# A change to a kernel

A Trainium2 kernel in Tile for eight cores. Each change is traced through the code before it is run; then its result is given, and at the end why.

## The inputs

From the reference program:

~~~python
kernel_name = 'mk_xattn_seq_d2_seqx_r2_ea539b'
~~~

The reference program's inputs, by name, type and shape, before any split over the cores:

~~~text
x: bfloat16 [4, 1024, 512]
ctx_768: bfloat16 [4, 1024, 384]
L0_xattn_Wq: bfloat16 [512, 1024]
L0_xattn_Wk: bfloat16 [384, 1024]
L0_xattn_Wv: bfloat16 [384, 1024]
L0_xattn_Wo: bfloat16 [1024, 512]
L0_xattn_bo: bfloat16 [512]
L0_xattn_gamma: bfloat16 [512]
L0_xattn_beta: bfloat16 [512]
L1_xattn_norm_w: bfloat16 [512]
L1_xattn_wq: bfloat16 [512, 512]
L1_xattn_wkv: bfloat16 [384, 1024]
L1_xattn_wout: bfloat16 [512, 512]
~~~

## The kernel

This version passes the check below.

~~~python
import ml_dtypes
import numpy as np
from collections import deque
from contextlib import ExitStack
from concourse import bass, mybir
from concourse.libnrt import PhysicalAddress, logical_to_physical_core_id
from concourse.kernels.custom_comms.operand import get_peer_info
F32 = mybir.dt.float32
BF = mybir.dt.bfloat16
ALU = mybir.AluOpType
ACTF = mybir.ActivationFunctionType
AX = mybir.AxisListType
ET = mybir.EngineType
P = 128
SHIFT = 30.0
GROUPS = [list(range(8))]
def input_shard_spec():
    return {
        "x": (("core_a", "core_b"), "hbm", None),
        "ctx_768": (("core_a", "core_b"), "hbm", None),
    }
def _rope_tables():
    inv_freq = 1.0 / 10000.0 ** (np.arange(0, 32, 2, dtype=np.float32) / 32)
    t = np.arange(1024, dtype=np.float32)
    fr = np.einsum("i,j->ij", t, inv_freq).astype(np.float32)
    c, s = np.cos(fr), np.sin(fr)
    return np.ascontiguousarray(np.concatenate([c, c, -s, s], axis=-1).astype(ml_dtypes.bfloat16))
def _phys(arm, rank):
    base = arm.logical - arm.logical % 8
    phys = logical_to_physical_core_id(base + rank, arm.node_id_4)
    return PhysicalAddress.from_phys(phys, node_id=arm.node_id_4)
def _peer(arm, sender, rank):
    return get_peer_info(sender, _phys(arm, rank))
def kernel(tc, ins, outs):
    nc = tc.nc
    out = outs[0]
    pid = nc.sync.partition_id()
    half = pid % 2
    x_d = ins["x"].rearrange("a t d -> (a t) d")
    ctx_d = ins["ctx_768"].rearrange("a t d -> (a t) d")
    rope = nc.inline_tensor(_rope_tables(), name="rope_tab")
    ident_d = nc.inline_tensor(np.eye(128).astype(ml_dtypes.bfloat16), name="ident_tab")
    with ExitStack() as es:
        sb = es.enter_context(tc.tile_pool(name="sb", bufs=1))
        wk2 = es.enter_context(tc.tile_pool(name="wk2", bufs=2))
        pP = es.enter_context(tc.tile_pool(name="pP", bufs=6))
        psS = es.enter_context(tc.psum_pool(name="psS", bufs=3))
        psA = es.enter_context(tc.psum_pool(name="psA", bufs=1))
        psM = es.enter_context(tc.psum_pool(name="psM", bufs=1))
        mhalf = sb.tile([P, 16], F32, name="mhalf")
        nc.gpsimd.memset(mhalf[:], -0.5)
        ident = sb.tile([P, P], BF, name="ident")
        gb = sb.tile([P, 8], F32, name="gb")
        gam, bet = gb[:, 0:4], gb[:, 4:8]
        nw = sb.tile([P, 4], F32, name="nw")
        bo = sb.tile([P, 512], BF, name="bo")
        x_sb = sb.tile([P, 4, 512], BF, name="x_sb")
        ctx_sb = sb.tile([P, 4, 384], BF, name="ctx_sb")
        wk_sb = sb.tile([P, 3, 1024], BF, name="wk_sb")
        wq_sb = sb.tile([P, 4, 1024], BF, name="wq_sb", tag="wq")
        wv_sb = sb.tile([P, 3, 1024], BF, name="wv_sb")
        wo_sb = sb.tile([P, 8, 512], BF, name="wo_sb")
        w1q_sb = sb.tile([P, 4, 512], BF, name="w1q_sb")
        w1kv_sb = sb.tile([P, 3, 1024], BF, name="w1kv_sb")
        w1o_sb = sb.tile([P, 4, 512], BF, name="w1o_sb")
        rtab = sb.tile([P, 4, 4, 16], BF, name="rtab")
        x_r = x_d[:, :].rearrange("(n p) d -> p n d", p=P)
        ctx_r = ctx_d[:, :].rearrange("(n p) d -> p n d", p=P)
        wk_r = ins["L0_xattn_Wk"].rearrange("(k p) n -> p k n", p=P)
        wq_r = ins["L0_xattn_Wq"].rearrange("(k p) n -> p k n", p=P)
        wv_r = ins["L0_xattn_Wv"].rearrange("(k p) n -> p k n", p=P)
        small = sb.tile([P, 12], BF, name="small")
        nc.sync.dma_start(x_sb[:, 0:2, :], x_r[:, 0:2, :])
        nc.scalar.dma_start(ident[:], ident_d[:, :])
        nc.scalar.dma_start(ctx_sb[:], ctx_r)
        with nc.allow_non_contiguous_dma(reason="small"):
            nc.sync.dma_start(small[:, 0:4], ins["L0_xattn_gamma"].rearrange("(k p) -> p k", p=P))
            nc.sync.dma_start(small[:, 4:8], ins["L0_xattn_beta"].rearrange("(k p) -> p k", p=P))
        nc.sync.dma_start(wk_sb[:, :, 0:256], wk_r[:, :, 0:256])
        nc.scalar.dma_start(wq_sb[:, :, 0:256], wq_r[:, :, 0:256])
        nc.sync.dma_start(wv_sb[:, :, 0:512], wv_r[:, :, 0:512])
        nc.sync.dma_start(wk_sb[:, :, 256:1024], wk_r[:, :, 256:1024])
        nc.sync.dma_start(wq_sb[:, :, 256:1024], wq_r[:, :, 256:1024])
        nc.sync.dma_start(x_sb[:, 2:4, :], x_r[:, 2:4, :])
        nc.sync.dma_start(wv_sb[:, :, 512:1024], wv_r[:, :, 512:1024])
        with nc.allow_non_contiguous_dma(reason="small"):
            nc.sync.dma_start(small[:, 8:12], ins["L1_xattn_norm_w"].rearrange("(k p) -> p k", p=P))
        nc.sync.dma_start(bo[:], ins["L0_xattn_bo"].rearrange("(o n) -> o n", o=1).broadcast_to([P, 512]))
        nc.sync.dma_start(rtab[:].rearrange("p n a b -> p n (a b)"),
                          rope[bass.ds(half * 512, 512), :].rearrange("(n p) c -> p n c", p=P))
        nc.sync.dma_start(w1kv_sb[:], ins["L1_xattn_wkv"].rearrange("(k p) n -> p k n", p=P))
        nc.sync.dma_start(wo_sb[:], ins["L0_xattn_Wo"].rearrange("(k p) n -> p k n", p=P))
        nc.sync.dma_start(w1q_sb[:], ins["L1_xattn_wq"].rearrange("(k p) n -> p k n", p=P))
        nc.sync.dma_start(w1o_sb[:], ins["L1_xattn_wout"].rearrange("(k p) n -> p k n", p=P))
        KN, VN = 4 * 512, 4 * 8 * 65
        ctxT = sb.tile([P, 3, 512], BF, name="ctxT")
        hT = sb.tile([P, 4, 512], BF, name="hT", tag="hT")
        KVo = [sb.tile([P, KN + VN], BF, name=f"KVo{g}") for g in range(2)]
        KVr = [sb.tile([P, KN + VN], BF, name=f"KVr{g}") for g in range(2)]
        QT = sb.tile([P, 8, 512], BF, name="QT")
        part = sb.tile([P, 8, 260], F32, name="part", tag="part")
        O = sb.tile([P, 4, 1024], BF, name="O", tag="O")
        OT = sb.tile([P, 8, 512], BF, name="OT", tag="OT")
        x1 = sb.tile([P, 4, 512], F32, name="x1")
        K1N, V1N = 4 * 512, 4 * 16 * 33
        KV1o = sb.tile([P, K1N + V1N], BF, name="KV1o")
        KV1r = sb.tile([P, K1N + V1N], BF, name="KV1r")
        Q1z = sb.tile([P, 4, 4, 2, 128], BF, name="Q1z")
        q1t = sb.tile([P, 4, 2, 512], BF, name="q1t")
        k1n = sb.tile([P, 4, 512], BF, name="k1n", tag="k1n")
        R0 = sb.tile([P, 16, 4], F32, name="R0")
        R1 = sb.tile([P, 4, 16], F32, name="R1")
        def kt_ap(t, g, p4):
            return t[g][:, p4 * 512:(p4 + 1) * 512]
        def v_ap(t, g):
            return t[g][:, KN:KN + VN].rearrange("p (k h d) -> p k h d", k=4, d=65)
        def v1_ap(t):
            return t[:, K1N:K1N + V1N].rearrange("p (k h d) -> p k h d", k=4, d=33)
        for g in range(2):
            nc.vector.memset(v_ap(KVo, g)[:, :, :, 64:65], 1.0)
        nc.vector.memset(v1_ap(KV1o)[:, :, :, 32:33], 1.0)
        def ring(name, shape, dt):
            return psS.tile(shape, dt, name=name, tag="S")
        def mbank(name, shape, dt):
            return psM.tile(shape, dt, name=name, tag="M")
        def ecopy(eng, dst, src):
            if eng == "a":
                nc.scalar.copy(dst, src)
            else:
                nc.vector.tensor_copy(dst, src)
        st = sb.tile([P, 4, 6], F32, name="st")
        mv = sb.tile([P, 4, 2], F32, name="mv")
        rstd = sb.tile([P, 4], F32, name="rstd")
        xh = sb.tile([P, 4, 512], BF, name="xh", tag="xh")
        def layernorm(b):
            for n in (2 * b, 2 * b + 1):
                nc.vector.bn_stats(st[:, n, :], x_sb[:, n, :])
                nc.vector.bn_aggr(mv[:, n, :], st[:, n, :])
            sl = slice(2 * b, 2 * b + 2)
            nc.vector.tensor_scalar(rstd[:, sl], mv[:, sl, 1], 1e-5, None, ALU.add)
            nc.gpsimd.tensor_tensor(rstd[:, sl], rstd[:, sl], mhalf[:, 0:2], ALU.pow)
            for n in (2 * b, 2 * b + 1):
                nc.vector.tensor_scalar(xh[:, n, :], x_sb[:, n, :], mv[:, n, 0:1], rstd[:, n:n + 1],
                                        ALU.subtract, ALU.mult)
        man = tc.manual_schedule(engines={ET.PE, ET.Activation, ET.DVE, ET.Pool})
        man.__enter__()
        layernorm(0)
        nc.gpsimd.tensor_copy(gb[:], small[:, 0:8])
        CYC = 0.52
        def t_ctx():
            pa = ring("tp", [P, 1024], BF)
            pb = ring("tp", [P, 512], BF)
            for k in range(3):
                for n in range(4):
                    t, c = (pa, k * 4 + n) if k < 2 else (pb, n)
                    nc.tensor.transpose(t[:, c * P:(c + 1) * P], ctx_sb[:, n, k * P:(k + 1) * P], ident[:])
            nc.scalar.copy(ctxT[:, 0:2, :].rearrange("p k c -> p (k c)"), pa[:])
            return lambda: nc.vector.tensor_copy(ctxT[:, 2, :], pb[:])
        def t_h(b, al=mbank):
            ps = al("tp", [P, 1024], BF)
            for k in range(4):
                for n in range(2):
                    nc.tensor.transpose(ps[:, (k * 2 + n) * P:(k * 2 + n + 1) * P],
                                        xh[:, 2 * b + n, k * P:(k + 1) * P], ident[:])
            for k in range(4):
                nc.vector.tensor_scalar(hT[:, k, b * 256:(b + 1) * 256], ps[:, k * 256:(k + 1) * 256],
                                        gam[:, k:k + 1], bet[:, k:k + 1], ALU.mult, ALU.add)
            yield CYC
        def q_proj(b, p0, np_, e, al=mbank):
            ps = al("qp", [P, np_, 256], F32)
            for i in range(np_):
                p = p0 + i
                for k in range(4):
                    nc.tensor.matmul(ps[:, i, :], lhsT=wq_sb[:, k, p * P:(p + 1) * P],
                                     rhs=hT[:, k, b * 256:(b + 1) * 256], start=(k == 0), stop=(k == 3))
                if i < np_ - 1:
                    yield CYC
            ecopy(e, QT[:, p0:p0 + np_, b * 256:(b + 1) * 256], ps[:])
            yield CYC
        def k_proj(p0, np_, e, al=mbank):
            ps = al("kp", [P, np_, 512], F32)
            for i in range(np_):
                p = p0 + i
                for k in range(3):
                    nc.tensor.matmul(ps[:, i, :], lhsT=wk_sb[:, k, p * P:(p + 1) * P],
                                     rhs=ctxT[:, k, :], start=(k == 0), stop=(k == 2))
                if i < np_ - 1:
                    yield 0.8
            o = (p0 % 4) * 512
            ecopy(e, KVo[p0 // 4][:, o:o + 512 * np_], ps[:].rearrange("p a c -> p (a c)"))
            yield 0.8
        def v_proj(kt0, g, e):
            ps = ring("vp", [P, 2, 512], F32)
            for i in range(2):
                kt = kt0 + i
                for k in range(3):
                    nc.tensor.matmul(ps[:, i, :], lhsT=ctxT[:, k, kt * P:(kt + 1) * P],
                                     rhs=wv_sb[:, k, g * 512:(g + 1) * 512], start=(k == 0), stop=(k == 2))
                if i == 0:
                    yield 0.8
            ecopy(e, v_ap(KVo, g)[:, kt0:kt0 + 2, :, 0:64], ps[:].rearrange("p a (h d) -> p a h d", d=64))
            yield 0.8
        def ot_tr(b, g):
            ps = mbank("otp", [P, 4, 256], BF)
            for i in range(4):
                p = 4 * g + i
                for n in range(2):
                    nc.tensor.transpose(ps[:, i, n * P:(n + 1) * P], O[:, 2 * b + n, p * P:(p + 1) * P], ident[:])
            nc.vector.tensor_copy(OT[:, 4 * g:4 * g + 4, b * 256:(b + 1) * 256], ps[:])
            yield CYC
        rst = sb.tile([P, 4, 6], F32, name="rst")
        rmv = sb.tile([P, 4, 2], F32, name="rmv")
        rr = sb.tile([P, 4], F32, name="rr")
        xn = sb.tile([P, 4, 512], BF, name="xn", tag="xh")
        xnT = sb.tile([P, 4, 512], BF, name="xnT")
        def wo_proj(q):
            ps = mbank("wo", [P, 512], F32)
            for p in range(8):
                nc.tensor.matmul(ps[:], lhsT=OT[:, p, q * P:(q + 1) * P], rhs=wo_sb[:, p, :],
                                 start=(p == 0), stop=(p == 7))
                if p % 2 and p < 7:
                    yield CYC
            nc.vector.scalar_tensor_tensor(x1[:, q, :], ps[:], 0.125, x1[:, q, :], ALU.mult, ALU.add)
            def post():
                nc.vector.bn_stats(rst[:, q, :], x1[:, q, :])
                nc.vector.bn_aggr(rmv[:, q, :], rst[:, q, :])
                yield
                nc.vector.scalar_tensor_tensor(rr[:, q:q + 1], rmv[:, q, 0:1], rmv[:, q, 0:1], rmv[:, q, 1:2],
                                               ALU.mult, ALU.add)
                nc.vector.tensor_scalar(rr[:, q:q + 1], rr[:, q:q + 1], 1e-5, None, ALU.add)
                nc.gpsimd.tensor_tensor(rr[:, q:q + 1], rr[:, q:q + 1], mhalf[:, 0:1], ALU.pow)
                yield
                nc.vector.tensor_scalar(xn[:, q, :], x1[:, q, :], rr[:, q:q + 1], None, ALU.mult)
            vq.append(post())
            yield CYC
        def xn_tr(q):
            flush()
            ps = mbank("tp", [P, 512], BF)
            for k in range(4):
                nc.tensor.transpose(ps[:, k * P:(k + 1) * P], xn[:, q, k * P:(k + 1) * P], ident[:])
            nc.vector.tensor_copy(xnT[:, :, q * P:(q + 1) * P], ps[:].rearrange("p (k c) -> p k c", k=4))
            yield CYC / 2
        vq = deque()
        def flush():
            while vq:
                for _ in vq.popleft():
                    pass
        def rope_norm(raw, tab, write, qscale):
            t1 = wk2.tile([P, 512], BF, name="t1", tag="t1")
            t2 = wk2.tile([P, 512], BF, name="t2", tag="t2")
            ss = wk2.tile([P, 16], F32, name="ss", tag="ss")
            rnb = wk2.tile([P, 16], BF, name="rnb", tag="rnb")
            r4 = raw[:].rearrange("p (h a d) -> p h a d", a=2, d=16)
            o4 = t2[:].rearrange("p (h a d) -> p h a d", a=2, d=16)
            cosb = tab[:, 0:2, :].rearrange("p a d -> p (a d)").unsqueeze(1).broadcast_to([P, 16, 32])
            nsb = tab[:, 2, :].unsqueeze(1).broadcast_to([P, 16, 16])
            psb = tab[:, 3, :].unsqueeze(1).broadcast_to([P, 16, 16])
            nc.vector.tensor_tensor(t1[:].rearrange("p (h d) -> p h d", d=32),
                                    raw[:].rearrange("p (h d) -> p h d", d=32), cosb, ALU.mult)
            nc.vector.tensor_tensor(o4[:, :, 0, :], r4[:, :, 1, :], nsb, ALU.mult)
            nc.vector.tensor_tensor(o4[:, :, 1, :], r4[:, :, 0, :], psb, ALU.mult)
            yield
            nc.vector.tensor_tensor(t1[:], t1[:], t2[:], ALU.add)
            nc.vector.tensor_tensor(t2[:], t1[:], t1[:], ALU.mult)
            yield
            nc.vector.tensor_reduce(ss[:], t2[:].rearrange("p (h d) -> p h d", d=32), AX.X, ALU.add)
            nc.vector.tensor_scalar(ss[:], ss[:], 1e-24, qscale, ALU.max, ALU.mult)
            nc.gpsimd.tensor_tensor(rnb[:], ss[:], mhalf[:], ALU.pow)
            yield
            yield
            yield
            write(t1, rnb)
        def k1_proj(kt, e):
            ps = mbank("k1p", [P, 512], F32)
            for k in range(3):
                nc.tensor.matmul(ps[:], lhsT=ctxT[:, k, kt * P:(kt + 1) * P], rhs=w1kv_sb[:, k, 0:512],
                                 start=(k == 0), stop=(k == 2))
            def wr(t1, rnb):
                nc.vector.tensor_tensor(k1n[:, kt, :].rearrange("p (h d) -> p h d", d=32),
                                        t1[:].rearrange("p (h d) -> p h d", d=32),
                                        rnb[:].unsqueeze(2).broadcast_to([P, 16, 32]), ALU.mult)
            kv = wk2.tile([P, 512], BF, name="raw", tag="raw")
            ecopy(e, kv[:], ps[:])
            vq.append(rope_norm(kv, rtab[:, kt], wr, 1.0))
            yield 0.8
        def v1_proj(kt, e):
            ps = mbank("v1p", [P, 512], F32)
            for k in range(3):
                nc.tensor.matmul(ps[:], lhsT=ctxT[:, k, kt * P:(kt + 1) * P], rhs=w1kv_sb[:, k, 512:1024],
                                 start=(k == 0), stop=(k == 2))
            ecopy(e, v1_ap(KV1o)[:, kt, :, 0:32], ps[:].rearrange("p (h d) -> p h d", d=32))
            yield 0.8
        def k1_tr(g):
            flush()
            ps = mbank("k1t", [P, 1024], BF)
            for i in range(2):
                t = 2 * g + i
                for j in range(4):
                    nc.tensor.transpose(ps[:, (i * 4 + j) * P:(i * 4 + j + 1) * P],
                                        k1n[:, j, t * P:(t + 1) * P], ident[:])
            nc.vector.tensor_copy(KV1o[:, g * 1024:(g + 1) * 1024], ps[:])
            yield CYC
        def q1_proj(q):
            ps = mbank("q1p", [P, 512], F32)
            for k in range(4):
                nc.tensor.matmul(ps[:], lhsT=xnT[:, k, q * P:(q + 1) * P], rhs=w1q_sb[:, k, :],
                                 start=(k == 0), stop=(k == 3))
                if k == 1:
                    yield CYC
            def wr(t1, rnb):
                for par in range(2):
                    nc.vector.tensor_tensor(
                        q1t[:, q, par, :].rearrange("p (h a d) -> p h a d", a=2, d=32)[:, :, par, :],
                        t1[:].rearrange("p (h a d) -> p h a d", a=2, d=32)[:, :, par, :],
                        rnb[:].rearrange("p (h a) -> p h a", a=2)[:, :, par].unsqueeze(2).broadcast_to([P, 8, 32]),
                        ALU.mult)
            raw = wk2.tile([P, 512], BF, name="raw", tag="raw")
            nc.vector.tensor_copy(raw[:], ps[:])
            vq.append(rope_norm(raw, rtab[:, q], wr, 1.0 / 32.0))
            yield CYC
        def q1_tr(q):
            flush()
            ps = mbank("q1tp", [P, 1024], BF)
            for i in range(8):
                t, par = i // 2, i % 2
                nc.tensor.transpose(ps[:, i * P:(i + 1) * P], q1t[:, q, par, t * P:(t + 1) * P], ident[:])
            nc.vector.tensor_copy(Q1z[:, q].rearrange("p t a c -> p (t a c)"), ps[:])
            yield CYC
        O1 = sb.tile([P, 4, 512], BF, name="O1", tag="k1n")
        O1T = sb.tile([P, 4, 512], BF, name="O1T")
        yb = sb.tile([P, 4, 512], BF, name="yb")
        evs = {}
        def o1_tr(q):
            ps = mbank("o1t", [P, 512], BF)
            for k in range(4):
                nc.tensor.transpose(ps[:, k * P:(k + 1) * P], O1[:, q, k * P:(k + 1) * P], ident[:])
            nc.vector.tensor_copy(O1T[:, :, q * P:(q + 1) * P], ps[:].rearrange("p (k c) -> p k c", k=4))
            yield CYC / 2
        def w1o_proj(q):
            ps = mbank("w1o", [P, 512], F32)
            for k in range(4):
                nc.tensor.matmul(ps[:], lhsT=O1T[:, k, q * P:(q + 1) * P], rhs=w1o_sb[:, k, :],
                                 start=(k == 0), stop=(k == 3))
                if k == 1:
                    yield CYC
            nc.vector.tensor_tensor(yb[:, q, :], ps[:], x1[:, q, :], ALU.add)
            yield CYC
        o5 = out.rearrange("b (h n p) d -> (b h) n p d", h=2, p=P)
        evs = {}
        def out_buf(q):
            evs[q] = sb.tile([P, 7, 512], BF, name=f"ev{q}", tag=("wq", "part", "OT", "O")[q])
            nc.vector.memset(evs[q][:], 0.0)
        def send_out(q):
            ev = evs[q]
            nc.sync.dma_start(o5[0, q, :, :], yb[:, q, :])
            with tc.collective(replica_groups=GROUPS, shared_outs=[ev[:]], sems=1, stream=f"out{q}") as cc:
                for arm in tc.SwitchCoreId([ET.Pool], n=128):
                    r = arm.logical % 8
                    if r:
                        pr = _peer(arm, arm.pa, 0)
                        cc.remote_dma(ev[:, r - 1, :], yb[:, q, :], remote_sem=cc.sems[0], pid=pr.peer_pid,
                                      routing_id=pr.peer_routing_id, dma_engine_mask=pr.peer_dma_mask)
                    else:
                        cc.wait_entry_barrier(synchronizes=[])
                        inc = sum(bin(_peer(arm, _phys(arm, k), 0).peer_dma_mask).count("1") for k in range(1, 8))
                        cc.wait_inc(cc.sems[0], inc, acquire=[ev[:]])
            nc.sync.dma_start(o5[1:8, q, :, :].rearrange("r p d -> p r d"), ev[:])
        def pair_send(pieces, name):
            with tc.collective(replica_groups=GROUPS, shared_outs=[d[:] for d, _ in pieces],
                               sems=len(pieces), stream=name) as cc:
                for arm in tc.SwitchCoreId([ET.Pool], n=128):
                    pr = _peer(arm, arm.pa, (arm.logical % 8) ^ 1)
                    for (d, s), sem in zip(pieces, cc.sems):
                        cc.remote_dma(d[:], s[:], remote_sem=sem, pid=pr.peer_pid, routing_id=pr.peer_routing_id,
                                      dma_engine_mask=pr.peer_dma_mask)
                        cc.wait_inc(sem, bin(pr.peer_dma_mask).count("1"), acquire=[d[:]])
        def send_kv(g):
            pair_send([(KVr[g], KVo[g])], f"kv{g}")
        def send_kv1():
            pair_send([(KV1r, KV1o)], "l1")
        chunks = []
        for p in range(8):
            for kp in range(2):
                chunks.append(("A", 0, p, kp))
        for p in range(8):
            for kp in range(2, 4):
                chunks.append(("B", 0, p, kp))
        for p in range(8):
            for kp in range(4):
                chunks.append(("C", 1, p, kp))
        for q in range(4):
            for tp in range(2):
                for kt in range(8):
                    chunks.append(("D", q, tp, kt))
        n = len(chunks)
        st_S, st_P, acc = {}, {}, {}
        def src0(kt):
            return (KVo, kt) if kt < 4 else (KVr, kt - 4)
        def S(i):
            kind, b, u, kk = chunks[i]
            s = psS.tile([P, 2, 512], F32, name="S", tag="S")
            if kind != "D":
                for j in range(2):
                    T, kt = src0(2 * kk + j)
                    for h in range(2):
                        r = slice(64 * h, 64 * h + 64)
                        nc.tensor.matmul(s[:, h, j * 256:(j + 1) * 256],
                                         lhsT=kt_ap(T, u // 4, u % 4)[r, kt * P:(kt + 1) * P],
                                         rhs=QT[r, u, b * 256:(b + 1) * 256], start=True, stop=True,
                                         skip_group_check=True)
            else:
                T, kt = (KV1o, kk) if kk < 4 else (KV1r, kk - 4)
                for h in range(2):
                    r = slice(64 * h, 64 * h + 64)
                    for tt in range(2):
                        c = (2 * u + tt) * 512 + kt * P
                        nc.tensor.matmul(s[:, h, tt * 256:(tt + 1) * 256], lhsT=T[r, c:c + P],
                                         rhs=Q1z[r, b, 2 * u + tt].rearrange("p a c -> p (a c)"),
                                         start=True, stop=True, skip_group_check=True)
            st_S[i] = s
        def E(i):
            kind = chunks[i][0]
            pt = pP.tile([P, 2, 512], BF, name="Pt", tag="Pt")
            nc.scalar.activation(pt[:], st_S.pop(i)[:], ACTF.Exp, bias=(0.0 if kind == "D" else -SHIFT))
            st_P[i] = pt
        def A(i):
            kind, b, u, kk = chunks[i]
            pt = st_P.pop(i)
            if kind != "D":
                first, last = kk == (2 if kind == "B" else 0), kk == (1 if kind == "A" else 3)
                if first:
                    acc[0] = psA.tile([P, 512], F32, name="acc", tag="acc")
                a = acc[0]
                for j in range(2):
                    T, kt = src0(2 * kk + j)
                    for h in range(2):
                        for q in range(2):
                            o = (h * 2 + q) * 65
                            nc.tensor.matmul(a[:, o:o + 65],
                                             lhsT=pt[:, h, j * 256 + q * P:j * 256 + (q + 1) * P],
                                             rhs=v_ap(T, u // 4)[:, kt, 2 * (u % 4) + h, :],
                                             start=(first and j == 0 and h == 0 and q == 0),
                                             stop=(last and j == 1), skip_group_check=True)
                if last:
                    if kind == "A":
                        nc.vector.tensor_copy(part[:, u, :], a[:, 0:260])
                        return
                    t = a
                    if kind == "B":
                        t = wk2.tile([P, 260], F32, name="tot", tag="tot")
                        nc.vector.tensor_tensor(t[:], a[:, 0:260], part[:, u, :], ALU.add)
                    tv = t[:, 0:260].rearrange("p (h q d) -> p h q d", h=2, d=65)
                    rc = R0[:, 2 * u:2 * u + 2, 2 * b:2 * b + 2]
                    nc.vector.reciprocal(rc, tv[:, :, :, 64])
                    nc.vector.tensor_tensor(
                        O[:, 2 * b:2 * b + 2, u * P:(u + 1) * P].rearrange("p q (h d) -> p h q d", h=2),
                        tv[:, :, :, 0:64], rc.unsqueeze(3).broadcast_to([P, 2, 2, 64]), ALU.mult)
            else:
                if kk == 0:
                    acc[0] = psA.tile([P, 512], F32, name="acc", tag="acc")
                a = acc[0]
                T, kt = (KV1o, kk) if kk < 4 else (KV1r, kk - 4)
                for i in range(8):
                    tt, h, par = i // 4, (i // 2) % 2, i % 2
                    c = tt * 256 + par * P
                    nc.tensor.matmul(a[:, i * 33:(i + 1) * 33], lhsT=pt[:, h, c:c + P],
                                     rhs=v1_ap(T)[:, kt, 8 * u + i, :],
                                     start=(kk == 0 and i == 0), stop=(kk == 7), skip_group_check=True)
                if kk == 7:
                    tv = a[:, 0:264].rearrange("p (h d) -> p h d", d=33)
                    rc = R1[:, b, 8 * u:8 * u + 8]
                    nc.vector.reciprocal(rc, tv[:, :, 32])
                    nc.vector.tensor_tensor(
                        O1[:, b, u * 256:(u + 1) * 256].rearrange("p (h d) -> p h d", d=32),
                        tv[:, :, 0:32], rc.unsqueeze(2).broadcast_to([P, 8, 32]), ALU.mult)
        def late_prep():
            nc.gpsimd.tensor_copy(nw[:], small[:, 8:12])
            nc.gpsimd.memset(q1t[:], 0.0)
            for n in range(4):
                nc.gpsimd.tensor_tensor(x1[:, n, :], x_sb[:, n, :], bo[:], ALU.add)
            for k in range(4):
                nc.gpsimd.tensor_scalar(w1q_sb[:, k, :], w1q_sb[:, k, :], nw[:, k:k + 1], 0.0, ALU.mult, ALU.add)
        def run(g):
            for _ in g:
                pass
        ctx_rest = t_ctx()
        run(t_h(0))
        ctx_rest()
        run(k_proj(0, 1, "a"))
        run(q_proj(0, 0, 1, "v", ring))
        run(v_proj(0, 0, "a"))
        S(0)
        E(0)
        S(1)
        E(1)
        run(k_proj(1, 1, "v"))
        run(q_proj(0, 1, 1, "v", ring))
        tasks = []
        def add(r, d, fn, *a):
            tasks.append((r, d, fn, a))
        add(0, 0, v_proj, 2, 0, "v")
        for p in range(2, 8):
            add(0, p - 2, k_proj, p, 1, "a")
            if p % 2 == 0:
                add(0, p - 2, q_proj, 0, p, 2, "v")
            if p == 2:
                add(1, 1, layernorm, 1)
            if p == 4:
                add(2, 4, v_proj, 0, 1, "a")
                add(2, 4, send_kv, 0)
                add(2, 4, v_proj, 2, 1, "v")
                add(3, 4, late_prep)
        add(6, 6, send_kv, 1)
        add(7, 9, t_h, 1)
        add(8, 13, k1_proj, 0, "v")
        add(8, 13, v1_proj, 0, "a")
        add(8, 13, q_proj, 1, 0, 2, "a")
        add(10, 14, k1_proj, 1, "v")
        add(10, 14, v1_proj, 1, "a")
        add(12, 15, k1_proj, 2, "v")
        add(12, 15, v1_proj, 2, "a")
        add(14, 17, k1_proj, 3, "v")
        add(14, 17, v1_proj, 3, "a")
        add(14, 17, q_proj, 1, 2, 2, "a")
        add(17, 19, ot_tr, 0, 0)
        add(17, 19, ot_tr, 0, 1)
        add(18, 20, wo_proj, 0)
        add(20, 21, q_proj, 1, 4, 2, "a")
        add(21, 22, k1_tr, 0)
        add(21, 22, k1_tr, 1)
        add(21, 22, send_kv1)
        add(22, 24, xn_tr, 0)
        add(22, 25, q_proj, 1, 6, 2, "a")
        add(23, 25, q1_proj, 0)
        add(24, 29, wo_proj, 1)
        add(28, 29, q1_tr, 0)
        add(30, 31, xn_tr, 1)
        add(31, 33, q1_proj, 1)
        add(33, 35, ot_tr, 1, 0)
        add(33, 35, ot_tr, 1, 1)
        add(35, 37, q1_tr, 1)
        add(36, 44, wo_proj, 2)
        add(38, 44, out_buf, 0)
        add(40, 44, xn_tr, 2)
        add(41, 44, o1_tr, 0)
        add(42, 44, q1_proj, 2)
        add(42, 44, w1o_proj, 0)
        add(42, 44, out_buf, 1)
        add(43, 44, send_out, 0)
        add(45, 46, q1_tr, 2)
        add(46, 51, wo_proj, 3)
        add(49, 51, xn_tr, 3)
        add(50, 52, o1_tr, 1)
        add(51, 52, q1_proj, 3)
        add(51, 53, w1o_proj, 1)
        add(51, 53, send_out, 1)
        add(54, 54, q1_tr, 3)
        add(55, 56, out_buf, 2)
        add(56, 57, out_buf, 3)
        add(58, 60, o1_tr, 2)
        add(58, 61, w1o_proj, 2)
        add(58, 62, send_out, 2)
        for i in range(len(tasks) - 2, -1, -1):
            r, d, fn, a = tasks[i]
            tasks[i] = (r, min(d, tasks[i + 1][1]), fn, a)
        todo = deque(tasks)
        cur = [None, 0]
        def bg(m, budget):
            while budget > 0 or (cur[0] and cur[1] <= m) or (not cur[0] and todo and todo[0][1] <= m):
                if cur[0] is None:
                    if not todo or (todo[0][0] > m and todo[0][1] > m):
                        break
                    _, d, fn, a = todo.popleft()
                    g = fn(*a)
                    if g is None:
                        continue
                    cur[:] = [g, d]
                c = next(cur[0], None)
                if c is None:
                    cur[0] = None
                else:
                    budget -= c
            for g in list(vq)[:2]:
                if next(g, 0) == 0:
                    vq.remove(g)
        nper = n // 2
        for m in range(nper):
            for j in (2 * m + 2, 2 * m + 3):
                if j < n:
                    S(j)
                    E(j)
            w = 1.05 if m < 31 else 0.53
            bg(m, w / 2)
            for j in (2 * m, 2 * m + 1):
                A(j)
            bg(m, w / 2)
        bg(nper, 99)
        assert not todo and cur[0] is None
        run(o1_tr(3))
        run(w1o_proj(3))
        send_out(3)
        man.__exit__(None, None, None)
~~~

## The check

Each version is built for the chip and then run in the instruction-level simulator with its race detector on. The run must end, and the outputs must be finite and agree with the reference within bounds. A version can fail by a data race, a semaphore race, a deadlock, NaN or inf, wrong values, a read of memory that it has not written, or a refusal by the build. The simulator fills memory that was never written with NaN and refuses most reads of bytes that still belong to an earlier tile. Tile gives a tile its slot at its first write; tiles of one tag take their slots in the order in which the code first writes them, while other ready work may be reordered; a deadlock over slots is found when the kernel is built.

## Change 1, to the kernel above

~~~diff
--- before.py
+++ after.py
@@ -144,6 +144,11 @@
                                         ALU.subtract, ALU.mult)
         man = tc.manual_schedule(engines={ET.PE, ET.Activation, ET.DVE, ET.Pool})
         man.__enter__()
+        warm = sb.tile([P, 512], BF, name="warm", tag="raw0")
+        nc.vector.memset(warm[:], 0.0)
+        wps = ring("warm", [P, 512], F32)
+        for _ in range(9):
+            nc.tensor.matmul(wps[:], lhsT=warm[:, 0:P], rhs=warm[:], start=True, stop=True)
         layernorm(0)
         nc.gpsimd.tensor_copy(gb[:], small[:, 0:8])
         CYC = 0.52
@@ -155,16 +160,29 @@
                     t, c = (pa, k * 4 + n) if k < 2 else (pb, n)
                     nc.tensor.transpose(t[:, c * P:(c + 1) * P], ctx_sb[:, n, k * P:(k + 1) * P], ident[:])
             nc.scalar.copy(ctxT[:, 0:2, :].rearrange("p k c -> p (k c)"), pa[:])
-            return lambda: nc.vector.tensor_copy(ctxT[:, 2, :], pb[:])
-        def t_h(b, al=mbank):
-            ps = al("tp", [P, 1024], BF)
+            nc.scalar.copy(ctxT[:, 2, :], pb[:])
+        def h_evac(b, k, src, e):
+            o = hT[:, k, b * 256:(b + 1) * 256]
+            if e == "a":
+                nc.scalar.activation(o, src, ACTF.Identity, bias=bet[:, k:k + 1], scale=gam[:, k:k + 1])
+            else:
+                nc.vector.tensor_scalar(o, src, gam[:, k:k + 1], bet[:, k:k + 1], ALU.mult, ALU.add)
+        def t_h0():
+            ps = [ring("tp", [P, 512], BF) for _ in range(2)]
+            for n in range(2):
+                for k in range(4):
+                    nc.tensor.transpose(ps[k % 2][:, (k // 2) * 256 + n * P:(k // 2) * 256 + (n + 1) * P],
+                                        xh[:, n, k * P:(k + 1) * P], ident[:])
+            for k in range(4):
+                h_evac(0, k, ps[k % 2][:, (k // 2) * 256:(k // 2 + 1) * 256], "va"[k % 2])
+        def t_h1():
+            ps = mbank("tp", [P, 1024], BF)
             for k in range(4):
                 for n in range(2):
                     nc.tensor.transpose(ps[:, (k * 2 + n) * P:(k * 2 + n + 1) * P],
-                                        xh[:, 2 * b + n, k * P:(k + 1) * P], ident[:])
-            for k in range(4):
-                nc.vector.tensor_scalar(hT[:, k, b * 256:(b + 1) * 256], ps[:, k * 256:(k + 1) * 256],
-                                        gam[:, k:k + 1], bet[:, k:k + 1], ALU.mult, ALU.add)
+                                        xh[:, 2 + n, k * P:(k + 1) * P], ident[:])
+            for k in range(4):
+                h_evac(1, k, ps[:, k * 256:(k + 1) * 256], "v")
             yield CYC
         def q_proj(b, p0, np_, e, al=mbank):
             ps = al("qp", [P, np_, 256], F32)
@@ -196,8 +214,6 @@
                 for k in range(3):
                     nc.tensor.matmul(ps[:, i, :], lhsT=ctxT[:, k, kt * P:(kt + 1) * P],
                                      rhs=wv_sb[:, k, g * 512:(g + 1) * 512], start=(k == 0), stop=(k == 2))
-                if i == 0:
-                    yield 0.8
             ecopy(e, v_ap(KVo, g)[:, kt0:kt0 + 2, :, 0:64], ps[:].rearrange("p a (h d) -> p a h d", d=64))
             yield 0.8
         def ot_tr(b, g):
@@ -234,17 +250,12 @@
             vq.append(post())
             yield CYC
         def xn_tr(q):
-            flush()
             ps = mbank("tp", [P, 512], BF)
             for k in range(4):
                 nc.tensor.transpose(ps[:, k * P:(k + 1) * P], xn[:, q, k * P:(k + 1) * P], ident[:])
             nc.vector.tensor_copy(xnT[:, :, q * P:(q + 1) * P], ps[:].rearrange("p (k c) -> p k c", k=4))
             yield CYC / 2
         vq = deque()
-        def flush():
-            while vq:
-                for _ in vq.popleft():
-                    pass
         def rope_norm(raw, tab, write, qscale):
             t1 = wk2.tile([P, 512], BF, name="t1", tag="t1")
             t2 = wk2.tile([P, 512], BF, name="t2", tag="t2")
@@ -290,16 +301,12 @@
                                  start=(k == 0), stop=(k == 2))
             ecopy(e, v1_ap(KV1o)[:, kt, :, 0:32], ps[:].rearrange("p (h d) -> p h d", d=32))
             yield 0.8
-        def k1_tr(g):
-            flush()
-            ps = mbank("k1t", [P, 1024], BF)
-            for i in range(2):
-                t = 2 * g + i
-                for j in range(4):
-                    nc.tensor.transpose(ps[:, (i * 4 + j) * P:(i * 4 + j + 1) * P],
-                                        k1n[:, j, t * P:(t + 1) * P], ident[:])
-            nc.vector.tensor_copy(KV1o[:, g * 1024:(g + 1) * 1024], ps[:])
-            yield CYC
+        def k1_tr(kt):
+            ps = mbank("k1t", [P, 4, P], BF)
+            for t in range(4):
+                nc.tensor.transpose(ps[:, t, :], k1n[:, kt, t * P:(t + 1) * P], ident[:])
+            nc.vector.tensor_copy(KV1o[:, 0:K1N].rearrange("p (t c) -> p t c", t=4)[:, :, kt * P:(kt + 1) * P], ps[:])
+            yield CYC / 2
         def q1_proj(q):
             ps = mbank("q1p", [P, 512], F32)
             for k in range(4):
@@ -319,7 +326,6 @@
             vq.append(rope_norm(raw, rtab[:, q], wr, 1.0 / 32.0))
             yield CYC
         def q1_tr(q):
-            flush()
             ps = mbank("q1tp", [P, 1024], BF)
             for i in range(8):
                 t, par = i // 2, i % 2
@@ -473,129 +479,120 @@
                     nc.vector.tensor_tensor(
                         O1[:, b, u * 256:(u + 1) * 256].rearrange("p (h d) -> p h d", d=32),
                         tv[:, :, 0:32], rc.unsqueeze(2).broadcast_to([P, 8, 32]), ALU.mult)
-        def late_prep():
+        def run(g):
+            if g is not None:
+                for _ in g:
+                    pass
+        def x1_init(q):
+            nc.gpsimd.tensor_tensor(x1[:, q, :], x_sb[:, q, :], bo[:], ALU.add)
+        def w1q_scale(k):
+            nc.gpsimd.tensor_scalar(w1q_sb[:, k, :], w1q_sb[:, k, :], nw[:, k:k + 1], 0.0, ALU.mult, ALU.add)
+        def q1t_zero():
             nc.gpsimd.tensor_copy(nw[:], small[:, 8:12])
             nc.gpsimd.memset(q1t[:], 0.0)
-            for n in range(4):
-                nc.gpsimd.tensor_tensor(x1[:, n, :], x_sb[:, n, :], bo[:], ALU.add)
-            for k in range(4):
-                nc.gpsimd.tensor_scalar(w1q_sb[:, k, :], w1q_sb[:, k, :], nw[:, k:k + 1], 0.0, ALU.mult, ALU.add)
-        def run(g):
-            for _ in g:
-                pass
-        ctx_rest = t_ctx()
-        run(t_h(0))
-        ctx_rest()
+        slots = {}
+        def at(slot, fn, *a, step=1):
+            slots.setdefault(slot, []).append((fn, a, step))
+        at(0, v_proj, 2, 0, "v")
+        at(0, k_proj, 2, 1, "a")
+        at(1, q_proj, 0, 2, 2, "v")
+        at(1, layernorm, 1)
+        at(2, k_proj, 3, 1, "a")
+        at(3, v_proj, 0, 1, "v")
+        at(3, q1t_zero)
+        at(4, k_proj, 4, 1, "a")
+        at(5, q_proj, 0, 4, 2, "v", step=0)
+        at(5, send_kv, 0)
+        at(6, k_proj, 5, 1, "a")
+        at(7, v_proj, 2, 1, "v")
+        at(8, k_proj, 6, 1, "a")
+        at(9, q_proj, 0, 6, 2, "v", step=0)
+        at(10, k_proj, 7, 1, "a")
+        at(11, t_h1)
+        at(12, k1_proj, 0, "v")
+        at(12, send_kv, 1)
+        at(13, v1_proj, 0, "a")
+        at(14, q_proj, 1, 0, 2, "a")
+        for i in range(1, 4):
+            at(8 + 8 * i, k1_proj, i, "v") if i > 1 else at(17, k1_proj, i, "v")
+            at(9 + 8 * i, v1_proj, i, "a") if i > 1 else at(18, v1_proj, i, "a")
+            at(12 + 8 * i if i > 1 else 20, q_proj, 1, 2 * i, 2, "a")
+            at(8 + 2 * i, x1_init, i)
+        at(9, x1_init, 0)
+        for k in range(4):
+            at(20 + 2 * k, w1q_scale, k)
+            at((22, 26, 34, 42)[k], k1_tr, k)
+        at(43, send_kv1)
+        at(27, ot_tr, 0, 0)
+        at(33, ot_tr, 0, 1)
+        at(38, wo_proj, 0)
+        at(44, wo_proj, 1)
+        at(48, xn_tr, 0)
+        at(49, q1_proj, 0)
+        at(51, xn_tr, 1)
+        at(52, q1_proj, 1)
+        at(57, ot_tr, 1, 0)
+        at(59, q1_tr, 0)
+        at(62, q1_tr, 1)
+        at(65, ot_tr, 1, 1)
+        at(66, wo_proj, 2, step=2)
+        at(74, wo_proj, 3, step=2)
+        at(81, xn_tr, 2)
+        at(82, q1_proj, 2, step=2)
+        at(83, out_buf, 0)
+        at(85, o1_tr, 0)
+        at(86, w1o_proj, 0, step=2)
+        at(89, send_out, 0)
+        at(89, xn_tr, 3)
+        at(92, q1_tr, 2)
+        at(93, q1_proj, 3, step=2)
+        at(94, out_buf, 1)
+        at(98, o1_tr, 1)
+        at(100, w1o_proj, 1, step=2)
+        at(103, send_out, 1)
+        at(104, q1_tr, 3)
+        at(106, out_buf, 2)
+        at(108, out_buf, 3)
+        at(114, o1_tr, 2)
+        at(116, w1o_proj, 2, step=2)
+        at(119, send_out, 2)
+        run_q = deque()
+        def bg(slot):
+            run_q.extend([fn, a, step, slot] for fn, a, step in slots.pop(slot, ()))
+            while run_q and run_q[0][3] <= slot:
+                it = run_q[0]
+                if it[0] is not None:
+                    it[1], it[0] = it[0](*it[1]), None
+                while it[1] is not None and next(it[1], None) is not None:
+                    if it[2]:
+                        it[3] = slot + it[2]
+                        break
+                else:
+                    run_q.popleft()
+            if vq and next(vq[0], 0) == 0:
+                vq.popleft()
+        t_ctx()
+        t_h0()
         run(k_proj(0, 1, "a"))
         run(q_proj(0, 0, 1, "v", ring))
-        run(v_proj(0, 0, "a"))
         S(0)
         E(0)
         S(1)
         E(1)
-        run(k_proj(1, 1, "v"))
+        run(k_proj(1, 1, "a"))
         run(q_proj(0, 1, 1, "v", ring))
-        tasks = []
-        def add(r, d, fn, *a):
-            tasks.append((r, d, fn, a))
-        add(0, 0, v_proj, 2, 0, "v")
-        for p in range(2, 8):
-            add(0, p - 2, k_proj, p, 1, "a")
-            if p % 2 == 0:
-                add(0, p - 2, q_proj, 0, p, 2, "v")
-            if p == 2:
-                add(1, 1, layernorm, 1)
-            if p == 4:
-                add(2, 4, v_proj, 0, 1, "a")
-                add(2, 4, send_kv, 0)
-                add(2, 4, v_proj, 2, 1, "v")
-                add(3, 4, late_prep)
-        add(6, 6, send_kv, 1)
-        add(7, 9, t_h, 1)
-        add(8, 13, k1_proj, 0, "v")
-        add(8, 13, v1_proj, 0, "a")
-        add(8, 13, q_proj, 1, 0, 2, "a")
-        add(10, 14, k1_proj, 1, "v")
-        add(10, 14, v1_proj, 1, "a")
-        add(12, 15, k1_proj, 2, "v")
-        add(12, 15, v1_proj, 2, "a")
-        add(14, 17, k1_proj, 3, "v")
-        add(14, 17, v1_proj, 3, "a")
-        add(14, 17, q_proj, 1, 2, 2, "a")
-        add(17, 19, ot_tr, 0, 0)
-        add(17, 19, ot_tr, 0, 1)
-        add(18, 20, wo_proj, 0)
-        add(20, 21, q_proj, 1, 4, 2, "a")
-        add(21, 22, k1_tr, 0)
-        add(21, 22, k1_tr, 1)
-        add(21, 22, send_kv1)
-        add(22, 24, xn_tr, 0)
-        add(22, 25, q_proj, 1, 6, 2, "a")
-        add(23, 25, q1_proj, 0)
-        add(24, 29, wo_proj, 1)
-        add(28, 29, q1_tr, 0)
-        add(30, 31, xn_tr, 1)
-        add(31, 33, q1_proj, 1)
-        add(33, 35, ot_tr, 1, 0)
-        add(33, 35, ot_tr, 1, 1)
-        add(35, 37, q1_tr, 1)
-        add(36, 44, wo_proj, 2)
-        add(38, 44, out_buf, 0)
-        add(40, 44, xn_tr, 2)
-        add(41, 44, o1_tr, 0)
-        add(42, 44, q1_proj, 2)
-        add(42, 44, w1o_proj, 0)
-        add(42, 44, out_buf, 1)
-        add(43, 44, send_out, 0)
-        add(45, 46, q1_tr, 2)
-        add(46, 51, wo_proj, 3)
-        add(49, 51, xn_tr, 3)
-        add(50, 52, o1_tr, 1)
-        add(51, 52, q1_proj, 3)
-        add(51, 53, w1o_proj, 1)
-        add(51, 53, send_out, 1)
-        add(54, 54, q1_tr, 3)
-        add(55, 56, out_buf, 2)
-        add(56, 57, out_buf, 3)
-        add(58, 60, o1_tr, 2)
-        add(58, 61, w1o_proj, 2)
-        add(58, 62, send_out, 2)
-        for i in range(len(tasks) - 2, -1, -1):
-            r, d, fn, a = tasks[i]
-            tasks[i] = (r, min(d, tasks[i + 1][1]), fn, a)
-        todo = deque(tasks)
-        cur = [None, 0]
-        def bg(m, budget):
-            while budget > 0 or (cur[0] and cur[1] <= m) or (not cur[0] and todo and todo[0][1] <= m):
-                if cur[0] is None:
-                    if not todo or (todo[0][0] > m and todo[0][1] > m):
-                        break
-                    _, d, fn, a = todo.popleft()
-                    g = fn(*a)
-                    if g is None:
-                        continue
-                    cur[:] = [g, d]
-                c = next(cur[0], None)
-                if c is None:
-                    cur[0] = None
-                else:
-                    budget -= c
-            for g in list(vq)[:2]:
-                if next(g, 0) == 0:
-                    vq.remove(g)
+        run(v_proj(0, 0, "v"))
         nper = n // 2
         for m in range(nper):
             for j in (2 * m + 2, 2 * m + 3):
                 if j < n:
                     S(j)
                     E(j)
-            w = 1.05 if m < 31 else 0.53
-            bg(m, w / 2)
+            bg(2 * m)
             for j in (2 * m, 2 * m + 1):
                 A(j)
-            bg(m, w / 2)
-        bg(nper, 99)
-        assert not todo and cur[0] is None
+            bg(2 * m + 1)
+        assert not slots and not run_q and not vq
         run(o1_tr(3))
         run(w1o_proj(3))
         send_out(3)
~~~

### Trace

1. Hunks in order.
 - Warm-up: new tile `warm` (tag `raw0`, 1024 bytes per partition), nine matmuls into a `psS` ring tile.
 - `t_ctx` copies `pb` itself. `t_h` splits into `t_h0` (two ring tiles, DVE and ACT evacuation through `h_evac`) and `t_h1`.
 - `v_proj` loses its middle yield.
 - `flush()` is removed from `xn_tr`, `k1_tr` and `q1_tr`. `k1_tr` now works per `kt`.
 - `late_prep` splits into `x1_init`, `w1q_scale` and `q1t_zero`.
 - The deadline queue becomes `at(slot, ...)` with a FIFO `run_q`. `bg` advances one `vq` step per slot. The prelude is reordered.

2. Does `warm` fit? Large `sb` tiles, in bytes per partition:
 - x_sb 4096, ctx 3072, wk 6144, wq 8192, wv 6144, wo 8192, w1q 4096, w1kv 6144, w1o 4096, rtab 512, ctxT 3072, hT 4096: 57856.
 - Four KV tiles of 8256 (33024), QT 8192, part 8320, O, OT and x1 24576: running total 131968.
 - KV1 pair 16640, Q1z and q1t 16384, k1n, xh, xnT, O1T and yb 20480, R0 and R1 512: 185984.
 - bo 1024, ident 256, small tiles 424: 187688.
 - `wk2` 2 × 4208 and `pP` 12288: 208392.
 
 Adding 1024 gives 209416. The Trainium skill's SBUF page gives about 208 KiB usable, 212992. Padding of small tiles to 32 bytes costs a few hundred bytes at most, so it fits.

3. Warm matmul operands: `nc.vector.memset(warm[:], 0.0)` precedes the reads. The output is 512 fp32, one bank, and every matmul has `start=True`. Nothing reads `wps`. The ring has three slots, and the order wps, pa, pb, ps0, ps1 only makes each tile wait for an earlier one's last access. `ps0` takes over from `wps`, which depends on no later work, and `ps1` from `pa`, which frees after the ACT copy. No cycle appears.

4. `t_h0` indexing: k=0 and k=2 go to `ps[0]` at columns 0 and 256, k=1 and k=3 to `ps[1]`. Each gets n*128 added, and evacuation reads `(k // 2) * 256` to +256. These match. `h_evac` on ACT uses fp32 [P,1] `bet` and `gam`, and `gb` is filled by the Pool copy before. It computes func(scale·in+bias), the same affine as on DVE.

5. The scheduler's rule. `bg(slot)` appends that slot's items, then serves the head. A yield with `step=1` does `it[3] = slot + it[2]` and breaks. The head then has a later slot, so the outer `while run_q and run_q[0][3] <= slot` ends. The `else` belongs to the inner `while`, so the item leaves only when exhausted. A task with one yield therefore blocks everything behind it until the next slot, and a task with two yields spans two slots.

6. The first trips by hand.
 - bg(0): `v_proj(2,0)` runs to its yield and `k_proj 2` waits.
 - bg(1): `v_proj` pops and `k_proj 2` runs to its yield. `q_proj(0,2,2)` and `layernorm(1)` wait.
 - bg(2): `k_proj 2` pops. `q_proj(0,2,2)` does i=0 and yields, because `if i < np_ - 1: yield CYC`. No evacuation has been issued.
 - bg(3): i=1, then `ecopy(e, QT[:, p0:p0 + np_, ...], ps[:])` writes QT[:, 2:4, 0:256].
 - bg(4): `q_proj` pops, `layernorm(1)` runs, `k_proj 3` runs.
 - bg(5): `v_proj(0,1)`.
 - bg(6): `q1t_zero`, then `k_proj 4`.
 - bg(7): `q_proj(0,4,2)` complete (step 0), `send_kv 0`, `k_proj 5`.
 - bg(8): `v_proj(2,1)`.

7. Question: are the K and Q slices there when S needs them? Loop m issues `S(j); E(j)` for j = 2m+2 and 2m+3 before `bg(2 * m)`. At m=0, S(2) and S(3) use u=1, whose `k_proj(1)` and `q_proj(0,1,1)` are in the prelude. That trip is sound.

 At m=1, after bg(1) and before bg(2), S(4) is issued. `chunks[4]` is ("A", 0, 2, 0), so u=2. It reads `kt_ap(T, 0, 2)`, written by `k_proj 2` in bg(1), and `rhs=QT[r, u, b * 256:(b + 1) * 256]`, that is QT[:, 2, 0:256]. By step 6 that slice is first written in bg(3). The prelude's `q_proj` calls wrote only p=0 and p=1.

8. Could something else have written it? QT is one `sb` tile whose only writer is `q_proj`, and no other tile carries its tag. Could the later write be ordered ahead of the read? Dependencies follow code order, so the write in bg(3) becomes a write after a read and waits for S(4). The read sees never-written bytes. The old code escaped because the task had deadline 0, so bg(0) finished it.

9. Is this isolated? At m=2, S(6) reads K slice u=3 before bg(4), where `k_proj 3` runs. At m=3, S(8) reads KVo1 slice 0 before bg(6), and its QT slice comes only in bg(7). For u=6, `q_proj(0,6,2)` runs in bg(10), while S(12) is issued at m=5 before bg(10). The lag persists through the first pass.

10. V reads: A(1) uses kt 2 and 3 after bg(0), where `v_proj(2,0)` finished. A(8) and A(9) come after bg(8), where `v_proj(2,1)` finished. These close. `send_kv(0)` in bg(7) follows k_proj 0 to 3 and both V halves.

11. Removed `flush()`: `rope_norm` needs six steps. `k1_proj 0` in slot 12 writes k1n[:,0] in slot 17, while `k1_tr 0` runs at 22. The others write at 23, 29 and 37 against reads at 26, 35 and 42. All follow their writes. `ot_tr(0,0)` at 27 needs O for u up to 3, done before bg(23). `ot_tr(0,1)` at 34 needs u=7, done before bg(31).

12. Weighing: nothing earlier than S(4) fails. S(4) reads QT[:, 2, 0:256], which no instruction has written, on every schedule. The forecast is a read of unwritten memory, met first at S(4).

Verdict before the run: it reads memory that it has not written, or goes out of bounds (chance of passing: 3 in 100).

### Result

The version read memory that it had not written, or went out of bounds.

~~~text
concourse.bass_interp.WorkerFailure: Worker process crashed during simulation: 1 (exit code 1), 2 (exit code 1), 3 (exit code 1), 4 (exit code 1), 5 (exit code 1), 6 (exit code 1), 7 (exit code 1), 8 (exit code 1)
Worker 1 raised RuntimeError: Attempt to read data for sbuf tensor QT_156 (id: 28) accessed memory that's uninitialized
(The other workers' errors are in this exception's `raised`, and on stderr.)
~~~

## Trying a fix

Steps 5 to 8 already found it: the message's `QT_156` (id 28), uninitialized in worker 1, is `QT`, read by S(4). Slices 2 and 3 must be copied by bg(1), so both queued projections ahead of `layernorm` need `step=0`; this also removes step 9's later lags.

~~~diff
--- before.py
+++ after.py
@@ -495,6 +495,6 @@
             slots.setdefault(slot, []).append((fn, a, step))
         at(0, v_proj, 2, 0, "v")
-        at(0, k_proj, 2, 1, "a")
-        at(1, q_proj, 0, 2, 2, "v")
+        at(0, k_proj, 2, 1, "a", step=0)
+        at(1, q_proj, 0, 2, 2, "v", step=0)
         at(1, layernorm, 1)
         at(2, k_proj, 3, 1, "a")
~~~

bg(1) now finishes K slice 2 and Q slices 2 and 3. K slices 3 to 7 then come in bg(2), 4, 6, 8 and 10, Q pairs in bg(5) and bg(9), each before its S. Later, xn 2 is written in 74, q1 2 in 90 with its transpose in 93, one slot before S(96). No tile is added. The remaining risk is a fault that the early crash hid, such as in the new ACT evacuation; the recount makes a pass likely. Chance of passing: 86 in 100.

The patched version passed the check.

The pass confirms that finishing both tasks by bg(1) cures the ordering fault; the patched version was not run on a chip. The edits were tested only together. "Slices 2 and 3 must be copied by bg(1)" is too strict: S(6), the first reader of slice 3, precedes bg(4), so bg(3) would do; one `ecopy` writes both. This `q_proj` gives up its spread over two slots. `k_proj` 2 did its work in one slot before as well, and now only stops holding back the tasks behind it.

## Why change 1 failed

The code's loop order decides: a producer must be issued before the loop position that issues its reader, and under the default step each numeric yield costs a slot: the closing one even when the work is finished, and the middle one of `q_proj` before its copy is issued. Before the change, deadline 0 made `bg` run the task to its end whatever its yields cost. A chip would be harmed: the matmuls would consume stale SBUF bytes as Q, giving wrong scores (not run).

The trace in hindsight. Step 7 decided it. Recounted, steps 6 to 8 and the cases named in step 9 hold, as do the byte sum 209416 and the k1n writes in slots 17, 23, 29 and 37. Step 9's closing sentence, that the lag persists through the first pass, overreaches: K slice 5 is written in bg(7), before S(10) at m=4, and K slice 7 in bg(10), before S(14) at m=6, so both are in time. Step 11 recounts only the `k1_tr` and `ot_tr` cases; it leaves `xn_tr` and `q1_tr` without a check, though they lost `flush()` as well. The patched version passed with both still without it. Step 9's late slices are in time there: `k_proj` 3 falls in bg(2), `k_proj` 4 in bg(4), `q_proj(0,4,2)` in bg(5) and `q_proj(0,6,2)` in bg(9), each before the S that reads it. The failing run settles which memory was unwritten, but not the slice.

To carry over. When a hand-written issue queue replaces deadlines with slots, run its first slots by hand, counting the slot that each yield costs, middle or closing, and check that every producer is issued before the loop position that issues its reader.
